# A change to a kernel

A Trainium2 kernel in raw Bass. Each change is traced through the code before it is run; then its result is given, and at the end why.

## The inputs

From the reference program:

~~~python
kernel_name = 'mk_xattn_seq_d1_seqx_r2_e61799'
_drawn_inputs = setup_inputs
def setup_inputs(seed: int=0):
    np.random.seed(seed)
    _w = jnp.asarray
    def _rec_inputs():
        import jax
        import jax.numpy as jnp
        _rk = jax.random.key(seed)
        x = -0.0003482 + 1 * jax.random.normal(jax.random.fold_in(_rk, 1), (2, 2048, 576), jnp.float32)
        _lenS = 2048 - jax.random.randint(jax.random.fold_in(_rk, 7), (2,), 0, max(1, 2048 // 4) + 1, jnp.int32)
        _lenS2 = 128 - jax.random.randint(jax.random.fold_in(_rk, 8), (2,), 0, max(1, 128 // 4) + 1, jnp.int32)
        _ctx_1152P = jax.random.normal(jax.random.fold_in(_rk, 11), (2, 16, 576), jnp.float32)
        _ctx_1152c = jax.random.dirichlet(jax.random.fold_in(_rk, 511), 0.3 * jnp.ones((16,), jnp.float32), (2, 128))
        _ctx_1152t = jnp.einsum('bsk,bkd->bsd', _ctx_1152c, _ctx_1152P)
        _ctx_1152t = _ctx_1152t * jax.lax.rsqrt(jnp.mean(jnp.square(_ctx_1152t)) + 1e-12) * 0.953939
        ctx_1152 = -0.000348611 + 1.00001 * (_ctx_1152t + 0.3 * jax.random.normal(jax.random.fold_in(_rk, 611), (2, 128, 576), jnp.float32))
        return (x, ctx_1152)
    x, ctx_1152 = _rec_inputs()
    def _L0_xattn_setup():
        import jax, jax.numpy as jnp
        import numpy as np
        HEADS = 16
        NUM_VIP = 136
        VIP_SCALE = 1.0
        def _heads(x, h):
            b, s, d = x.shape
            return x.reshape(b, s, h, d // h).transpose(0, 2, 1, 3)
        def _sdpa(q, k, v):
            scale = 1.0 / jnp.sqrt(jnp.asarray(q.shape[-1], q.dtype))
            scores = jnp.einsum('bhqd,bhkd->bhqk', q, k) * scale
            attn = jax.nn.softmax(scores, axis=-1)
            return jnp.einsum('bhqk,bhkd->bhqd', attn, v)
        key = jax.random.key(seed)
        ks = jax.random.split(key, 9)
        d = 576
        w = 0.02
        return {'hidden_states': jax.random.normal(ks[0], (2, 4096, d), jnp.float32), 'encoder_hidden_states': jax.random.normal(ks[1], (2, 286, d), jnp.float32), 'Wq': jax.random.normal(ks[2], (d, d), jnp.float32) * w, 'Wk': jax.random.normal(ks[3], (d, d), jnp.float32) * w, 'Wv': jax.random.normal(ks[4], (d, d), jnp.float32) * w, 'Wo': jax.random.normal(ks[5], (d, d), jnp.float32) * w, 'Wk_vip': jax.random.normal(ks[6], (d, d), jnp.float32) * w, 'Wv_vip': jax.random.normal(ks[7], (d, d), jnp.float32) * w, 'Wo_vip': jax.random.normal(ks[8], (d, d), jnp.float32) * w}
    _L0_xattn_all = _L0_xattn_setup()
    _L0_xattn_in = {k: v for k, v in _L0_xattn_all.items() if k in ('Wq', 'Wk', 'Wv', 'Wo', 'Wk_vip', 'Wv_vip', 'Wo_vip')}
    del _L0_xattn_all
    return {'x': x, 'ctx_1152': ctx_1152, 'L0_xattn_Wq': _L0_xattn_in['Wq'], 'L0_xattn_Wk': _L0_xattn_in['Wk'], 'L0_xattn_Wv': _L0_xattn_in['Wv'], 'L0_xattn_Wo': _L0_xattn_in['Wo'], 'L0_xattn_Wk_vip': _L0_xattn_in['Wk_vip'], 'L0_xattn_Wv_vip': _L0_xattn_in['Wv_vip'], 'L0_xattn_Wo_vip': _L0_xattn_in['Wo_vip']}
def setup_inputs(seed=0):
    import zlib
    import numpy as np
    out = dict(_drawn_inputs(seed))
    spreads = {}
    factors = {'L0_xattn_Wq': 3.091, 'L0_xattn_Wk': 5.936, 'L0_xattn_Wk_vip': 3.674}
    for name, (base, spread) in spreads.items():
        noise = np.random.default_rng([zlib.crc32(name.encode()), seed]).standard_normal(out[name].shape)
        drawn = base * np.exp(spread * noise) if base else spread * noise
        out[name] = jnp.asarray(drawn.astype(out[name].dtype))
    for name, factor in factors.items():
        out[name] = (out[name] * factor).astype(out[name].dtype)
    return out
~~~

## The kernel

This version passes the check below. Parts that the changes do not touch are left out, as marked.

~~~python
from contextlib import ExitStack
import numpy as np
import concourse.bass as bass
from concourse import mybir
F32 = mybir.dt.float32
F32R = mybir.dt.float32r
ALU = mybir.AluOpType
ACT = mybir.ActivationFunctionType
AX = mybir.AxisListType
NUM_VIP = 136
HEADS = 16
P = 128
TOK = 256
BLK = TOK // P
BATCHES = 2
PARTS = 3
CHUNKS = 5
SHARED = 4
# ... lines 19 to 22 left out
        rows = [head_dim * (PARTS * c + a) + d for a in range(PARTS) for d in range(head_dim)]
# ... lines 24 to 31 left out
def build(nc, dram, out):
    D = dram["wq"].shape[0]
    S = dram["x"].shape[1]
    HD = D // HEADS
    KEYS = dram["ctx"].shape[1] // BATCHES
    ENC = (KEYS - NUM_VIP) % KEYS
    VIP = KEYS - ENC
    STEPS = S // TOK
    FULL = D // P
    REST = D - FULL * P
    KC = FULL + 1
    HALF = D // 2
    SCALE = float(HD) ** -0.5
    _, SIZES = channel_order(HD)
    STARTS = [sum(SIZES[:c]) for c in range(CHUNKS)]
    WIDE = max(SIZES)
    LASTR = HD // SHARED
    QROWS = 3 * HD + 4
    MAXROW = 3 * HD
    TAIL = HD - 32
    ONB = HEADS * 32
    VIPCOL = ONB + 2 * HEADS * TAIL
    ONW = VIPCOL + HEADS * VIP
    PAIRS = HEADS // 2
    RING = 3
    assert REST == 64 == HEADS * TAIL and ONW == 6 * P and KEYS == P and HEADS * VIP == P
    assert HD + VIP + 2 <= VCOLS and QROWS <= P and sum(SIZES) == D
    def words(ap):
        return ap.bitcast(F32)
    with ExitStack() as ctx:
        def sem(name):
            return ctx.enter_context(nc.semaphore(name))
        def sb(name, shape, dt=F32, stack=ctx):
            return stack.enter_context(nc.sbuf_tensor(name, shape, dt))
        wq_hi = sb("wq_hi", [P, KC, D], F32R)
        wq_lo = sb("wq_lo", [P, KC, D], F32R)
        wo_hi = sb("wo_hi", [P, KC, D], F32R)
# ... lines 69 to 75 left out
        x_raw = sb("x_raw", [P, BATCHES, KC, TOK])
        x_hi = sb("x_hi", [P, KC, TOK], F32R)
        x_lo = sb("x_lo", [P, FULL, TOK], F32R)
        q_hi = sb("q_hi", [WIDE, CHUNKS, TOK], F32R)
        q_lo = sb("q_lo", [WIDE, CHUNKS, TOK], F32R)
        q_pack = sb("q_pack", [WIDE, BATCHES, HEADS, TOK], F32R)
        k_hi = q_pack[:, 1, 0:CHUNKS, :]
        k_lo = q_pack[:, 1, CHUNKS:2 * CHUNKS, :]
        neg_max = sb("neg_max", [P, BLK, 2, HEADS])
        nm_hi = sb("nm_hi", [2 * HEADS, TOK], F32R)
        nm_lo = sb("nm_lo", [2 * HEADS, TOK], F32R)
        r_sums = sb("r_sums", [P, BLK, HEADS, 2])
        with ExitStack() as early:
            def st(name, shape, dt=F32):
                return sb(name, shape, dt, early)
            raw_a = st("raw_a", [P, KC, D])
            ctx_t = st("ctx_t", [P, KC, BATCHES, KEYS])
            k_raw = st("k_raw", [WIDE, CHUNKS, BATCHES, KEYS])
            raw_c = st("raw_c", [P, KC, D])
            vv_t = st("vv_t", [P, KC, BATCHES, VIP])
            vv_diag = st("vv_diag", [P, BATCHES, KC, HEADS, VIP])
            raw_b = st("raw_b", [P, KC, D])
            mask_part = st("mask_part", [P, PARTS])
            mask_head = st("mask_head", [P, KC, HEADS])
            marks_raw = st("marks_raw", [4, KEYS])
            marks = st("marks", [4, KEYS], F32R)
            v_const = st("v_const", [KEYS, VCOLS - HD])
        probs = sb("probs", [P, RING, 2, TOK])
        o_norm = sb("o_norm", [P, BLK, ONW])
        ot_hi = sb("ot_hi", [P, BLK, 6, P], F32R)
# ... lines 106 to 120 stand in the diff
            sem(n) for n in ("xhi_rdy", "xlo_rdy", "q_ps", "qhi_rdy", "qlo_rdy", "guide_ps", "guide_max", "nmt_ps",
                             "nmhi_rdy", "nmlo_rdy", "s_ps", "p_rdy", "pv_ps", "sums_rdy", "on_rdy", "ot_ps",
                             "othi_rdy", "otlo_rdy", "y_ps", "y_rdy", "res_in", "y_out"))
        def ps(name, shape):
            return ctx.enter_context(nc.psum_tensor(name, shape, F32))
        s_bank = [ps(f"s_bank{i}", [P, 2, TOK]) for i in range(2)]
        v_bank = [ps(f"v_bank{t}", [P, PAIRS, VCOLS]) for t in range(BLK)]
        q_bank = [ps(f"q_bank{i}", [P, 512]) for i in range(2)]
# ... lines 129 to 142 stand in the diff
        y_dst = out.rearrange("b (j t p) e -> b j p t e", t=BLK, p=P)
# ... lines 144 to 154 stand in the diff
            return (j, 0) if b == 1 else (j - 1, 1)
        def has_last(j, b):
            return b == 1 or not (isinstance(j, int) and j == 0)
        END = (STEPS - 1, BATCHES - 1)
        @block.sync
        def _(sp):
            def load_x(j, b):
                src = x_src[BATCHES * j + b] if isinstance(j, int) else x_src[bass.ds(BATCHES * j + b, 1)].rearrange("o c n -> (o c) n")
                sp.dma_start(x_raw[:, b, 0:FULL, :], src[0:FULL * P].rearrange("(c p) n -> p c n", p=P)).then_inc(x_in[b], 16)
                for half in range(2):
# ... lines 165 to 187 stand in the diff
                reach(sp, y_rdy, 4 * (BATCHES * j + b))
                src = r_src[b, j] if isinstance(j, int) else r_src[b, bass.ds(j, 1)].rearrange("o p t e -> (o p) t e")
                sp.dma_start(resid[:], src).then_inc(res_in, 16)
            def store(j, b):
                sp.wait_ge(y_rdy, 4 * (BATCHES * j + b + 1))
                dst = y_dst[b, j] if isinstance(j, int) else y_dst[b, bass.ds(j, 1)].rearrange("o p t e -> (o p) t e")
                sp.dma_start(dst, y[:]).then_inc(y_out, 16)
            def unit(j, b, last):
                u = BATCHES * j + b
                if not last:
                    sp.wait_ge(xlo_rdy, u + 1)
# ... lines 199 to 201 left out
                nj, nb = next_unit(j, b)
                if not (last and b == 1):
                    pack(nj, nb)
                    bring_max(nj, nb)
                if has_last(j, b):
                    store(*last_unit(j, b))
            def load(name, dst, landed, twice=False):
                w = dram[name]
# ... lines 210 to 231 stand in the diff
                for a in range(PARTS):
                    sp.dma_start(words(k_pack[row:row + HD, a:a + PARTS * (CHUNKS - 1) + 1:PARTS].rearrange("p h b k -> p h (b k)")),
                                 words(src[a * HD:(a + 1) * HD, :, :])).then_inc(kpacked, 16)
                sp.dma_start(words(k_pack[row:row + HD, HEADS - 1].rearrange("p b k -> p (b k)")),
                             words(src[PARTS * HD:PARTS * HD + LASTR, 0:SHARED, :])).then_inc(kpacked, 16)
# ... lines 237 to 247 stand in the diff
            steps(sp, step)
            load_residual(*END)
            store(*END)
            sp.wait_ge(y_out, 16 * BATCHES * STEPS)
        @block.tensor
        def _(pe):
# ... lines 254 to 261 stand in the diff
                    pe.wait_ge(qlo_rdy, CHUNKS * u + c - 1)
                m, at, bank = SIZES[c], STARTS[c], q_bank[c % 2]
                terms = []
                for kk in range(FULL):
                    terms += [(wq_hi, x_hi, kk, P), (wq_hi, x_lo, kk, P), (wq_lo, x_hi, kk, P)]
                terms += [(wq_hi, x_hi, FULL, P), (wq_lo, x_hi, FULL, REST)]
                for n, (w, x, kk, k) in enumerate(terms):
                    mm = pe.matmul(bank[0:m, 0:TOK], w[0:k, kk, at:at + m], x[0:k, kk, :],
                                   start=(n == 0), stop=(n == len(terms) - 1))
                mm.then_inc(q_ps, 1)
# ... lines 272 to 279 stand in the diff
                    pe.wait_ge(guide_max, JOBS * u + i - 1)
                bank = q_bank[(i + 1) % 2]
# ... lines 282 to 288 stand in the diff
            def turn_max(j, b):
                u = BATCHES * j + b
                pe.wait_ge(guide_max, JOBS * (u + 1))
                reach(pe, p_rdy, PAIRS * u - 1)
                for t in range(BLK):
                    mm = pe.transpose(s_bank[0][0:2 * HEADS, 0, t * P:(t + 1) * P],
                                      neg_max[:, t].rearrange("p g h -> p (g h)"), ident[:])
                mm.then_inc(nmt_ps, 1)
            def scores(j, b, k):
                u = BATCHES * j + b
                if k == 0:
                    pe.wait_ge(packed[b], 16 * PACKS * (j + 1))
                    pe.wait_ge(max_in[b], 16 * MAXES * (j + 1))
                reach(pe, p_rdy, PAIRS * u + k - 1)
                for a in range(2):
                    mm = pe.matmul(s_bank[k % 2][:, a, :], k_pack[:, 2 * k + a, b, :], q_pack[0:QROWS, b, 2 * k + a, :],
                                   start=True, stop=True)
                mm.then_inc(s_ps, 1)
            def values(j, b, k):
                u = BATCHES * j + b
                pe.wait_ge(p_rdy, PAIRS * u + k + 1)
                if k % (PAIRS // 2) == 0:
                    reach(pe, on_rdy, 2 * BLK * u + BLK * (k // (PAIRS // 2)))
                for t in range(BLK):
                    for a in range(2):
                        h = 2 * k + a
                        mm = pe.matmul(v_bank[t][:, h % PAIRS, :], probs[:, k % RING, a, t * P:(t + 1) * P],
                                       v_ext[:, b, h, :], start=True, stop=True)
                mm.then_inc(pv_ps, 1)
            def turn_o(j, b, t):
                u = BATCHES * j + b
                pe.wait_ge(on_rdy, 2 * BLK * u + BLK + t + 1)
                for half, chunks in enumerate((range(4), range(4, 6))):
                    if isinstance(u, int) and u == 0 and t == 0:
                        pe.wait_ge(vwlo_rdy, 3 + half)
                    elif t == 0:
                        reach(pe, y_rdy, 4 * u - 1 + half)
                    else:
                        pe.wait_ge(otlo_rdy, 4 * u + 1 + half)
                    for c in chunks:
# ... lines 329 to 335 stand in the diff
                    pe.wait_ge(vwlo_rdy, 4)
                if t == 0:
                    pe.wait_ge(otlo_rdy, 4 * u + 3 + n)
                else:
                    pe.wait_ge(y_rdy, 4 * u + 1 + n)
                cols = slice(n * HALF, (n + 1) * HALF)
                terms = []
                for c in range(FULL):
                    terms += [(ot_hi, wo_hi[:, c, cols], c, P), (ot_lo, wo_hi[:, c, cols], c, P), (ot_hi, wo_lo[:, c, cols], c, P)]
                terms += [(ot_hi, wo_hi[:, FULL, cols], FULL, P), (ot_hi, wo_lo[0:REST, FULL, cols], FULL, REST)]
# ... lines 346 to 380 stand in the diff
                values(j, b, 5)
                next_guide(4)
                next_guide(5)
                last_output(1)
                next_guide(6)
                next_guide(7)
                scores(j, b, 7)
# ... lines 388 to 409 stand in the diff
                for kk in range(KC):
# ... lines 411 to 424 stand in the diff
                    pe.wait_ge(ld_wov, 32)
                    pe.wait_ge(v_rdy, 2)
                if b == 1:
                    pe.wait_ge(vwlo_rdy, n + 1)
                for e in range(KC):
# ... lines 430 to 440 stand in the diff
            pe.wait_ge(kdiag0_rdy, PARTS)
            pe.wait_ge(ld_wv, 32)
            for i in range(4):
# ... lines 444 to 456 stand in the diff
            def step(j, last):
                for b in range(BATCHES):
                    unit(j, b, last)
            steps(pe, step)
            for t in range(BLK):
                turn_o(*END, t)
            for t in range(BLK):
                for n in range(2):
# ... lines 465 to 471 stand in the diff
                                  v_const[:, None, :].to_broadcast([KEYS, BATCHES * HEADS, VCOLS - HD])).then_inc(vext_const, 1)
            pool.wait_ge(kraw_rdy, CHUNKS)
# ... lines 474 to 479 stand in the diff
                    m = size(e)
                    nc.gpsimd.tensor_tensor(vv_diag[0:m, b, e], vv_t[0:m, e, b, None, :].to_broadcast([m, HEADS, VIP]),
# ... lines 482 to 487 stand in the diff
                u = BATCHES * j + b
                act.wait_ge(x_in[b], 48 * (j + 1))
                reach(act, q_ps, CHUNKS * u)
                nc.scalar.copy(x_hi[:], x_raw[:, b]).then_inc(xhi_rdy, 1)
            def queries(j, b, c):
                u = BATCHES * j + b
                act.wait_ge(q_ps, CHUNKS * u + c + 1)
                if c == 0:
                    reach(act, guide_ps, JOBS * u)
                    reach(act, packed[1 - b], 16 * PACKS * (j + b))
                nc.scalar.copy(q_hi[0:SIZES[c], c, :], q_bank[c % 2][0:SIZES[c], 0:TOK]).then_inc(qhi_rdy, 1)
# ... lines 499 to 503 left out
            def exponentials(j, b, k):
                u = BATCHES * j + b
                act.wait_ge(s_ps, PAIRS * u + k + 1)
                reach(act, pv_ps, PAIRS * u + k + 1 - RING)
                nc.scalar.activation(probs[:, k % RING], s_bank[k % 2][:], ACT.Exp, scale=SCALE).then_inc(p_rdy, 1)
            def turned(j, b, t, half):
                u = BATCHES * j + b
                act.wait_ge(ot_ps, 4 * u + 2 * t + half + 1)
                reach(act, y_ps, 4 * u - 2 + 2 * t)
                a, z = (0, 4) if half == 0 else (4, 6)
                nc.scalar.copy(ot_hi[:, t, a:z], o_bank[half][:, 0:(z - a) * P].rearrange("p (c n) -> p c n", n=P)).then_inc(othi_rdy, 1)
            def vip_weights(b, n):
                act.wait_ge(vw_ps, 2 * b + n + 1)
                nc.scalar.copy(vw_hi[:, b, n * HALF:(n + 1) * HALF], o_bank[n][:, 0:HALF]).then_inc(vwhi_rdy, 1)
# ... lines 518 to 552 stand in the diff
            for b in range(BATCHES):
                for n in range(2):
# ... lines 555 to 562 stand in the diff
                    unit(j, b, last)
            steps(act, step)
            for t in range(BLK):
                turned(*END, t, 0)
# ... lines 567 to 578 stand in the diff
                nc.vector.tensor_tensor(q_lo[0:SIZES[c], c, :], q_bank[c % 2][0:SIZES[c], 0:TOK], q_hi[0:SIZES[c], c, :],
                                        ALU.subtract).then_inc(qlo_rdy, 1)
            def maximum(j, b, i):
                u = BATCHES * j + b
                c, t = i // BLK, i % BLK
                dve.wait_ge(guide_ps, JOBS * u + i + 1)
# ... lines 585 to 587 left out
                bank = q_bank[(i + 1) % 2][:, 0:heads * KEYS].rearrange("p (h k) -> p h k", k=KEYS)
# ... lines 589 to 595 left out
            def divide(j, b, half, t):
# ... lines 597 to 603 left out
                bank = v_bank[t]
# ... lines 605 to 616 left out
            def turned(j, b, t, half):
                u = BATCHES * j + b
                dve.wait_ge(othi_rdy, 4 * u + 2 * t + half + 1)
                if half == 0:
                    nc.vector.tensor_tensor(ot_lo[:, t, 0:4], o_bank[0][:].rearrange("p (c n) -> p c n", n=P),
                                            ot_hi[:, t, 0:4], ALU.subtract).then_inc(otlo_rdy, 1)
                else:
                    nc.vector.tensor_tensor(ot_lo[:, t, 5], o_bank[1][:, P:2 * P], ot_hi[:, t, 5], ALU.subtract)
                    nc.vector.tensor_tensor(ot_hi[REST:P, t, 4], o_bank[1][REST:P, 0:P], ot_hi[REST:P, t, 4],
                                            ALU.subtract).then_inc(otlo_rdy, 1)
            def output(j, b, t, n):
                u = BATCHES * j + b
                dve.wait_ge(y_ps, 4 * u + 2 * t + n + 1)
                if t == 0 and n == 0:
                    dve.wait_ge(res_in, 16 * (u + 1))
                    reach(dve, y_out, 16 * u)
                cols = slice(n * HALF, (n + 1) * HALF)
                nc.vector.tensor_tensor(y[:, t, cols], o_bank[n][:, 0:HALF], resid[:, t, cols], ALU.add).then_inc(y_rdy, 1)
            def unit(j, b, last):
                nj, nb = next_unit(j, b)
                more = not (last and b == 1)
                before = has_last(j, b)
                def last_output(g):
                    if before:
                        output(*last_unit(j, b), g // 2, g % 2)
                    else:
                        vip_weights(g // 2, g % 2)
                def next_maximum(i):
                    if more:
                        maximum(nj, nb, i)
                for k in range(CHUNKS):
                    if more:
                        queries(nj, nb, k)
# ... lines 650 to 693 stand in the diff
            for c in range(CHUNKS):
                queries(0, 0, c)
                if c < PARTS:
                    nc.vector.tensor_scalar(k_diag[:, 0, :, c, :], k_raw[:, :, 0, :], mask_part[0:WIDE, c:c + 1],
                                            None, ALU.mult).then_inc(kdiag0_rdy, 1)
# ... lines 699 to 705 stand in the diff
            nc.vector.tensor_copy(vv_t[0:REST, FULL], v_flat[0][0:REST, n:n + BATCHES * VIP].rearrange("p (b k) -> p b k", b=BATCHES)).then_inc(vv_rdy, 1)
            def step(j, last):
                for b in range(BATCHES):
                    unit(j, b, last)
            steps(dve, step)
# ... lines 711 to 716 left out
def kernel(x, ctx_1152, L0_xattn_Wq, L0_xattn_Wk, L0_xattn_Wv, L0_xattn_Wo, L0_xattn_Wk_vip, L0_xattn_Wv_vip,
# ... lines 718 to 720 left out
    x, ctx = np.asarray(x), np.asarray(ctx_1152)
    B, S, D = x.shape
    keys = ctx.shape[1]
# ... lines 724 to 728 left out
    def turned(w, rows=slice(None), cols=slice(None)):
        return c(np.asarray(w).T[rows][:, cols])
# ... lines 731 to 759 left out
    dram = {n: nc.dram_tensor(f"in_{n}", a.shape, F32, kind="ExternalInput").ap() for n, a in arrays.items()}
# ... lines 761 to 764 left out
~~~

## The check

Each version is built for the chip and then run in the instruction-level simulator with its race detector on. The run must end, and the outputs must be finite and agree with the reference within bounds. A version can fail by a data race, a semaphore race, a deadlock, NaN or inf, wrong values, a read of memory that it has not written, or a refusal by the build. The simulator fills memory that was never written with NaN and refuses most reads of bytes that still belong to an earlier tile.

## Change 1, to the kernel above

~~~diff
--- before.py
+++ after.py
@@ -106,15 +106,18 @@
         ot_lo = sb("ot_lo", [P, BLK, 6, P], F32R)
         resid = sb("resid", [P, BLK, D])
         y = sb("y", [P, BLK, D])
-        (ld_ctx, ld_wk, ld_wkv, ld_wv, ld_wvv, ld_wov, ld_wo, ld_wq, ld_small, vext_zero, vext_const, k_ps, kraw_rdy,
-         khi_rdy, klo_rdy, marks_rdy, kpacked, kdiag0_rdy, kdiag1_rdy, kraw_zero, v_ps, v_rdy, vv_ps, vv_rdy, diag_rdy, vw_ps, vwhi_rdy,
-         vwlo_rdy, wqhi_rdy, wqlo_rdy, wohi_rdy, wolo_rdy) = (
-            sem(n) for n in ("ld_ctx", "ld_wk", "ld_wkv", "ld_wv", "ld_wvv", "ld_wov", "ld_wo", "ld_wq", "ld_small",
-                             "vext_zero", "vext_const", "k_ps", "kraw_rdy", "khi_rdy", "klo_rdy", "marks_rdy",
-                             "kpacked", "kdiag0_rdy", "kdiag1_rdy", "kraw_zero", "v_ps", "v_rdy", "vv_ps", "vv_rdy", "diag_rdy", "vw_ps",
-                             "vwhi_rdy", "vwlo_rdy", "wqhi_rdy", "wqlo_rdy", "wohi_rdy", "wolo_rdy"))
+        ld_keys = [sem(f"ld_keys{kk}") for kk in range(KC)]
+        (ld_wkv, ld_wv, ld_wvv, ld_wov, ld_wo, ld_wq, ld_small, vext_zero, vext_const, k_ps, kraw_rdy,
+         khi_rdy, klo_rdy, marks_rdy, kpacked, kdiag0_rdy, kdiag1_rdy, kraw_zero, v_ps, v_rdy, vv_ps, vv_rdy,
+         diag_rdy, vw_ps, vwhi_rdy, vwlo_rdy, wqhi_rdy, wqlo_rdy, wohi_rdy, wolo_rdy) = (
+            sem(n) for n in ("ld_wkv", "ld_wv", "ld_wvv", "ld_wov", "ld_wo", "ld_wq", "ld_small", "vext_zero",
+                             "vext_const", "k_ps", "kraw_rdy", "khi_rdy", "klo_rdy", "marks_rdy", "kpacked",
+                             "kdiag0_rdy", "kdiag1_rdy", "kraw_zero", "v_ps", "v_rdy", "vv_ps", "vv_rdy",
+                             "diag_rdy", "vw_ps", "vwhi_rdy", "vwlo_rdy", "wqhi_rdy", "wqlo_rdy", "wohi_rdy",
+                             "wolo_rdy"))
         x_in = [sem(f"x_in{b}") for b in range(BATCHES)]
         packed = [sem(f"packed{b}") for b in range(BATCHES)]
+        last_packed = [sem(f"last_packed{b}") for b in range(BATCHES)]
         max_in = [sem(f"max_in{b}") for b in range(BATCHES)]
         (xhi_rdy, xlo_rdy, q_ps, qhi_rdy, qlo_rdy, guide_ps, guide_max, nmt_ps, nmhi_rdy, nmlo_rdy, s_ps, p_rdy,
          pv_ps, sums_rdy, on_rdy, ot_ps, othi_rdy, otlo_rdy, y_ps, y_rdy, res_in, y_out) = (
@@ -129,14 +132,17 @@
         o_bank = [ps(f"o_bank{i}", [P, 512]) for i in range(2)]
         v_flat = [bank[:].rearrange("p h n -> p (h n)") for bank in v_bank]
         s_flat = [bank[:].rearrange("p a n -> p (a n)") for bank in s_bank]
+        key_bank = [q_bank[0], q_bank[1], o_bank[0], o_bank[1], v_flat[0]]
         value_bank = [o_bank[0][:], o_bank[1][:], s_flat[0], s_flat[1]]
         block = ctx.enter_context(nc.Block())
         def size(kk):
             return P if kk < FULL else REST
         SMALLS = 5
         KPACKS = 3 * (PARTS + 1) + 1
-        PACKS = 3 * (PARTS + 1)
-        MAXES = 4
+        PACKS = 3 * PARTS
+        MAXES = 2
+        OUTER = 3
+        WQ_PIECES = ((0, 2), (2, 4), (4, KC))
         JOBS = CHUNKS * BLK
         x_src = dram["xt"]
         r_src = dram["x"].rearrange("b (j t p) e -> b j p t e", t=BLK, p=P)
@@ -144,11 +150,11 @@
         def reach(eng, s, count):
             if not (isinstance(count, int) and count <= 0):
                 eng.wait_ge(s, count)
-        def steps(eng, first_last_and_between):
-            first_last_and_between(0, False)
+        def steps(eng, step):
+            step(0, False)
             with eng.Fori(1, STEPS - 1) as j:
-                first_last_and_between(j, False)
-            first_last_and_between(STEPS - 1, True)
+                step(j, False)
+            step(STEPS - 1, True)
         def next_unit(j, b):
             return (j, 1) if b == 0 else (j + 1, 0)
         def last_unit(j, b):
@@ -165,23 +171,23 @@
                     sp.dma_start(x_raw[half * REST:(half + 1) * REST, b, FULL, :], src[FULL * P:D]).then_inc(x_in[b], 16)
             def pack(j, b):
                 u = BATCHES * j + b
+                sp.wait_ge(qhi_rdy, CHUNKS * u + SHARED)
+                sp.wait_ge(qlo_rdy, CHUNKS * u + SHARED)
+                for row, src in ((0, q_hi), (2 * HD, q_hi), (HD, q_lo)):
+                    sp.dma_start(words(q_pack[row:row + HD, b, HEADS - 1, :]),
+                                 words(src[PARTS * HD:PARTS * HD + LASTR, 0:SHARED, :])).then_inc(last_packed[b], 16)
                 sp.wait_ge(qhi_rdy, CHUNKS * (u + 1))
+                sp.wait_ge(qlo_rdy, CHUNKS * (u + 1))
                 for row, src in ((0, q_hi), (2 * HD, q_hi), (HD, q_lo)):
-                    if row == HD:
-                        sp.wait_ge(qlo_rdy, CHUNKS * (u + 1))
                     for a in range(PARTS):
                         sp.dma_start(words(q_pack[row:row + HD, b, a:a + PARTS * (CHUNKS - 1) + 1:PARTS, :]),
                                      words(src[a * HD:(a + 1) * HD, :, :])).then_inc(packed[b], 16)
-                    sp.dma_start(words(q_pack[row:row + HD, b, HEADS - 1, :]),
-                                 words(src[PARTS * HD:PARTS * HD + LASTR, 0:SHARED, :])).then_inc(packed[b], 16)
             def bring_max(j, b):
                 u = BATCHES * j + b
                 sp.wait_ge(nmhi_rdy, u + 1)
+                sp.dma_start(words(q_pack[MAXROW:MAXROW + 2, b, :, :]), words(nm_hi[:])).then_inc(max_in[b], 16)
                 sp.wait_ge(nmlo_rdy, u + 1)
-                for r in range(4):
-                    src, g = (nm_hi, nm_lo)[r // 2], r % 2
-                    sp.dma_start(words(q_pack[MAXROW + r:MAXROW + r + 1, b, :, :]),
-                                 words(src[g * HEADS:(g + 1) * HEADS, :])).then_inc(max_in[b], 16)
+                sp.dma_start(words(q_pack[MAXROW + 2:MAXROW + 4, b, :, :]), words(nm_lo[:])).then_inc(max_in[b], 16)
             def load_residual(j, b):
                 if isinstance(j, int) and j == 0 and b == 0:
                     sp.wait_ge(wolo_rdy, 1)
@@ -210,22 +216,23 @@
                 sp.dma_start(dst[:, 0:FULL, :], w[0:FULL * P, :].rearrange("(c p) n -> p c n", p=P)).then_inc(landed, 16)
                 for half in range(1 + twice):
                     sp.dma_start(dst[half * REST:(half + 1) * REST, FULL, :], w[FULL * P:D, :]).then_inc(landed, 16)
-            load("ctx", ctx_t[:].rearrange("p c b k -> p c (b k)"), ld_ctx)
-            load("wk", raw_a, ld_wk)
+            for kk in range(KC):
+                rows, at = size(kk), kk * P
+                sp.dma_start(ctx_t[0:rows, kk].rearrange("p b k -> p (b k)"), dram["ctx"][at:at + rows, :]).then_inc(ld_keys[kk], 16)
+                sp.dma_start(raw_a[0:rows, kk], dram["wk"][at:at + rows, :]).then_inc(ld_keys[kk], 16)
             load("wkv", raw_b, ld_wkv)
+            load_x(0, 0)
             load("wq", raw_c, ld_wq, twice=True)
-            load_x(0, 0)
             sp.dma_start(mask_part[:], dram["mask_part"]).then_inc(ld_small, 16)
             sp.dma_start(mask_head[:], dram["mask_head"]).then_inc(ld_small, 16)
             sp.dma_start(marks_raw[:], dram["marks"]).then_inc(ld_small, 16)
             sp.dma_start(ident[:], dram["ident"]).then_inc(ld_small, 16)
             sp.dma_start(v_const[:], dram["v_const"]).then_inc(ld_small, 16)
-            sp.wait_ge(wqhi_rdy, 1)
-            sp.wait_ge(wqlo_rdy, 1)
+            sp.wait_ge(wqhi_rdy, len(WQ_PIECES))
+            sp.wait_ge(wqlo_rdy, len(WQ_PIECES))
             load("wv", raw_c, ld_wv)
             sp.wait_ge(k_ps, CHUNKS)
             load("wvv", raw_a, ld_wvv)
-            load("wov", raw_b, ld_wov)
             sp.wait_ge(khi_rdy, 1)
             sp.wait_ge(klo_rdy, 1)
             for row, src in ((0, k_hi), (HD, k_hi), (2 * HD, k_lo)):
@@ -237,11 +244,12 @@
             sp.wait_ge(marks_rdy, 1)
             sp.dma_start(words(k_pack[MAXROW:MAXROW + 4].rearrange("p h b k -> p (h b) k")),
                          words(marks[:])[:, None, :].to_broadcast([4, HEADS * BATCHES, KEYS])).then_inc(kpacked, 16)
-            sp.wait_ge(v_ps, 4)
-            load("wo", raw_c, ld_wo, twice=True)
+            load("wov", raw_b, ld_wov)
             load_x(0, 1)
             pack(0, 0)
             bring_max(0, 0)
+            sp.wait_ge(v_ps, 4)
+            load("wo", raw_c, ld_wo, twice=True)
             def step(j, last):
                 for b in range(BATCHES):
                     unit(j, b, last)
@@ -254,8 +262,7 @@
             def queries(j, b, c):
                 u = BATCHES * j + b
                 if c == 0:
-                    sp_wait = xlo_rdy
-                    pe.wait_ge(sp_wait, u + 1)
+                    pe.wait_ge(xlo_rdy, u + 1)
                 if c < 2:
                     reach(pe, guide_max, JOBS * u)
                 else:
@@ -272,8 +279,6 @@
             def guide(j, b, i):
                 u = BATCHES * j + b
                 c, t = i // BLK, i % BLK
-                if i == 0:
-                    pe.wait_ge(qhi_rdy, CHUNKS * (u + 1))
                 if i < 2:
                     pe.wait_ge(qlo_rdy, CHUNKS * u + 4 + i)
                 else:
@@ -282,7 +287,7 @@
                 mm = pe.matmul(bank[:, 0:PARTS * KEYS], q_hi[0:SIZES[c], c, t * P:(t + 1) * P],
                                k_diag[0:SIZES[c], b, c, :, :], start=True, stop=True)
                 if c == CHUNKS - 1:
-                    pe.wait_ge(packed[b], 16 * PACKS * (j + 1))
+                    pe.wait_ge(last_packed[b], 16 * 3 * (j + 1))
                     mm = pe.matmul(bank[:, PARTS * KEYS:512], q_pack[0:MAXROW, b, HEADS - 1, t * P:(t + 1) * P],
                                    k_pack[0:MAXROW, HEADS - 1, b, :], start=True, stop=True)
                 mm.then_inc(guide_ps, 1)
@@ -329,7 +334,7 @@
                         mm = pe.transpose(o_bank[half][:, (c % 4) * P:(c % 4 + 1) * P],
                                           o_norm[:, t, c * P:(c + 1) * P], ident[:])
                     mm.then_inc(ot_ps, 1)
-            def output(j, b, t, n):
+            def output(j, b, t, n, between=None):
                 u = BATCHES * j + b
                 if isinstance(u, int) and u == 0 and t == 0 and n == 0:
                     pe.wait_ge(wolo_rdy, 1)
@@ -346,35 +351,49 @@
                 terms += [(ot_hi, vw_hi[:, b, cols], 5, P), (ot_lo, vw_hi[:, b, cols], 5, P), (ot_hi, vw_lo[:, b, cols], 5, P)]
                 for i, (o, w, c, k) in enumerate(terms):
                     mm = pe.matmul(o_bank[n][:, 0:HALF], o[0:k, t, c, :], w, start=(i == 0), stop=(i == len(terms) - 1))
+                    if between is not None and i == len(terms) // 2:
+                        between()
                 mm.then_inc(y_ps, 1)
             def unit(j, b, last):
                 nj, nb = next_unit(j, b)
                 more, before = not (last and b == 1), has_last(j, b)
-                def last_output(g):
+                def last_output(g, between=None):
                     if before:
-                        output(*last_unit(j, b), g // 2, g % 2)
+                        output(*last_unit(j, b), g // 2, g % 2, between)
                     else:
                         vip_weights(g // 2, g % 2)
+                        if between is not None:
+                            between()
+                def last_turn(t):
+                    if before:
+                        turn_o(*last_unit(j, b), t)
+                def next_queries(c):
+                    if more:
+                        queries(nj, nb, c)
                 def next_guide(i):
                     if more:
                         guide(nj, nb, i)
-                for k in range(CHUNKS):
-                    if more and k == 0:
-                        queries(nj, nb, 0)
+                next_queries(0)
+                last_turn(0)
+                scores(j, b, 0)
+                scores(j, b, 1)
+                next_queries(1)
+                values(j, b, 0)
+                last_turn(1)
+                values(j, b, 1)
+                for k in (2, 3):
                     scores(j, b, k)
-                    if before and k < BLK:
-                        turn_o(*last_unit(j, b), k)
-                    if more and k > 0:
-                        queries(nj, nb, k)
-                    if k >= 1:
-                        values(j, b, k - 1)
+                    next_queries(k)
+                    values(j, b, k)
+                scores(j, b, 4)
+                next_queries(4)
+                scores(j, b, 5)
                 if more and b == 0 and isinstance(j, int) and j == 0:
                     pe.wait_ge(kdiag1_rdy, PARTS)
-                scores(j, b, 5)
+                next_guide(0)
+                values(j, b, 4)
+                next_guide(1)
                 last_output(0)
-                next_guide(0)
-                next_guide(1)
-                values(j, b, 4)
                 next_guide(2)
                 next_guide(3)
                 scores(j, b, 6)
@@ -388,22 +407,21 @@
                 values(j, b, 6)
                 next_guide(8)
                 next_guide(9)
-                last_output(2)
+                values(j, b, 7)
                 if more:
-                    turn_max(nj, nb)
-                values(j, b, 7)
+                    last_output(2, between=lambda: turn_max(nj, nb))
+                else:
+                    last_output(2)
                 last_output(3)
-            def keys(c):
-                m, at, bank = SIZES[c], STARTS[c], q_bank[c % 2]
-                if c >= 2:
-                    pe.wait_ge(kraw_rdy, c - 1)
+            def text_keys(c, kk):
+                m, at = SIZES[c], STARTS[c]
+                pe.matmul(key_bank[c][0:m, 0:BATCHES * ENC], raw_a[0:size(kk), kk, at:at + m],
+                          ctx_t[0:size(kk), kk, :, 0:ENC], start=(kk == 0), stop=(kk == KC - 1))
+            def vip_keys(c):
+                m, at = SIZES[c], STARTS[c]
+                n = BATCHES * VIP
                 for kk in range(KC):
-                    pe.matmul(bank[0:m, 0:BATCHES * KEYS], raw_a[0:size(kk), kk, at:at + m],
-                              ctx_t[0:size(kk), kk, :, :], start=(kk == 0), stop=(kk == KC - 1))
-                if c == 0:
-                    pe.wait_ge(ld_wkv, 32)
-                for kk in range(KC):
-                    mm = pe.matmul(bank[0:m, BATCHES * KEYS:BATCHES * (KEYS + VIP)], raw_b[0:size(kk), kk, at:at + m],
+                    mm = pe.matmul(v_flat[1][0:m, c * n:(c + 1) * n], raw_b[0:size(kk), kk, at:at + m],
                                    ctx_t[0:size(kk), kk, :, ENC:KEYS], start=(kk == 0), stop=(kk == KC - 1))
                 mm.then_inc(k_ps, 1)
             def text_values(b, n):
@@ -411,14 +429,15 @@
                     mm = pe.matmul(value_bank[2 * b + n][0:ENC, 0:HALF], ctx_t[0:size(kk), kk, b, 0:ENC],
                                    raw_c[0:size(kk), kk, n * HALF:(n + 1) * HALF], start=(kk == 0), stop=(kk == KC - 1))
                 mm.then_inc(v_ps, 1)
-            def vip_values():
-                pe.wait_ge(ld_wvv, 32)
+            def vip_values(e):
+                if e == 0:
+                    pe.wait_ge(ld_wvv, 32)
                 n = BATCHES * VIP
-                for e in range(KC):
-                    for kk in range(KC):
-                        mm = pe.matmul(v_flat[0][0:size(e), e * n:(e + 1) * n], raw_a[0:size(kk), kk, e * P:e * P + size(e)],
-                                       ctx_t[0:size(kk), kk, :, ENC:KEYS], start=(kk == 0), stop=(kk == KC - 1))
-                mm.then_inc(vv_ps, 1)
+                for kk in range(KC):
+                    mm = pe.matmul(v_flat[0][0:size(e), e * n:(e + 1) * n], raw_a[0:size(kk), kk, e * P:e * P + size(e)],
+                                   ctx_t[0:size(kk), kk, :, ENC:KEYS], start=(kk == 0), stop=(kk == KC - 1))
+                if e == KC - 1:
+                    mm.then_inc(vv_ps, 1)
             def vip_weights(b, n):
                 if b == 0 and n == 0:
                     pe.wait_ge(diag_rdy, BATCHES * KC)
@@ -430,11 +449,19 @@
                     mm = pe.matmul(o_bank[n][:, 0:HALF], vv_diag[0:size(e), b, e, :, :],
                                    raw_b[0:size(e), e, n * HALF:(n + 1) * HALF], start=(e == 0), stop=(e == KC - 1))
                 mm.then_inc(vw_ps, 1)
-            pe.wait_ge(ld_ctx, 32)
-            pe.wait_ge(ld_wk, 32)
+            for kk in range(OUTER):
+                pe.wait_ge(ld_keys[kk], 32)
+                for c in range(CHUNKS):
+                    text_keys(c, kk)
+            for kk in range(OUTER, KC):
+                pe.wait_ge(ld_keys[kk], 32)
             for c in range(CHUNKS):
-                keys(c)
-            pe.wait_ge(wqlo_rdy, 1)
+                for kk in range(OUTER, KC):
+                    text_keys(c, kk)
+                if c == 0:
+                    pe.wait_ge(ld_wkv, 32)
+                vip_keys(c)
+            pe.wait_ge(wqlo_rdy, len(WQ_PIECES))
             pe.wait_ge(kraw_rdy, CHUNKS)
             for c in range(CHUNKS):
                 queries(0, 0, c)
@@ -444,13 +471,14 @@
                 guide(0, 0, 2 * i)
                 guide(0, 0, 2 * i + 1)
                 text_values(i // 2, i % 2)
+                vip_values(i)
             pe.wait_ge(kpacked, 16 * KPACKS)
             guide(0, 0, 8)
             guide(0, 0, 9)
+            vip_values(KC - 1)
             pe.wait_ge(ld_small, 16 * SMALLS)
             pe.wait_ge(v_rdy, 3)
             turn_max(0, 0)
-            vip_values()
             pe.wait_ge(v_rdy, 4)
             pe.wait_ge(vext_const, 1)
             pe.wait_ge(vv_rdy, 2)
@@ -465,7 +493,14 @@
                     output(*END, t, n)
         @block.gpsimd
         def _(pool):
+            def split_x(j, b):
+                u = BATCHES * j + b
+                pool.wait_ge(xhi_rdy, u + 1)
+                nc.gpsimd.tensor_tensor(x_lo[:], x_raw[:, b, 0:FULL], x_hi[:, 0:FULL], ALU.subtract)
+                nc.gpsimd.tensor_tensor(x_hi[REST:P, FULL], x_raw[REST:P, b, FULL], x_hi[REST:P, FULL],
+                                        ALU.subtract).then_inc(xlo_rdy, 1)
             nc.gpsimd.memset(v_ext[:], 0.0).then_inc(vext_zero, 1)
+            split_x(0, 0)
             pool.wait_ge(ld_small, 16 * SMALLS)
             pool.wait_ge(vext_zero, 1)
             nc.gpsimd.tensor_copy(v_ext[:, :, :, HD:VCOLS].rearrange("p b h n -> p (b h) n"),
@@ -474,6 +509,7 @@
             for a in range(PARTS):
                 nc.gpsimd.tensor_scalar(k_diag[:, 1, :, a, :], k_raw[:, :, 1, :], mask_part[0:WIDE, a:a + 1],
                                         None, ALU.mult).then_inc(kdiag1_rdy, 1)
+            split_x(0, 1)
             pool.wait_ge(vv_rdy, 2)
             for b in range(BATCHES):
                 for e in range(KC):
@@ -482,6 +518,11 @@
                                             mask_head[0:m, e, :, None].to_broadcast([m, HEADS, VIP]), ALU.mult).then_inc(diag_rdy, 1)
             pool.wait_ge(wohi_rdy, 1)
             nc.gpsimd.tensor_tensor(wo_lo[:], raw_c[:], wo_hi[:], ALU.subtract).then_inc(wolo_rdy, 1)
+            def step(j, last):
+                for b in range(BATCHES):
+                    if not last:
+                        split_x(j + 1, b)
+            steps(pool, step)
         @block.scalar
         def _(act):
             def split_x(j, b):
@@ -518,35 +559,49 @@
             def unit(j, b, last):
                 nj, nb = next_unit(j, b)
                 more = not (last and b == 1)
-                for k in range(PAIRS):
-                    if more and k == 0:
-                        queries(nj, nb, 0)
+                before = has_last(j, b)
+                def next_queries(c):
+                    if more:
+                        queries(nj, nb, c)
+                def last_turned(t):
+                    if before:
+                        turned(*last_unit(j, b), t, 0)
+                        turned(*last_unit(j, b), t, 1)
+                next_queries(0)
+                last_turned(0)
+                exponentials(j, b, 0)
+                exponentials(j, b, 1)
+                next_queries(1)
+                last_turned(1)
+                for k in (2, 3, 4):
                     exponentials(j, b, k)
-                    if has_last(j, b) and k < BLK:
-                        turned(*last_unit(j, b), k, 0)
-                        turned(*last_unit(j, b), k, 1)
-                    if more and 0 < k < CHUNKS:
-                        queries(nj, nb, k)
-                    if not last and k == CHUNKS:
-                        split_x(j + 1, b)
-                    if not has_last(j, b):
-                        if k == 2:
-                            act.wait_ge(ld_wo, 48)
-                            nc.scalar.copy(wo_hi[:], raw_c[:]).then_inc(wohi_rdy, 1)
-                        if k >= CHUNKS:
-                            vip_weights((k - CHUNKS) // 2, (k - CHUNKS) % 2)
+                    next_queries(k)
+                exponentials(j, b, 5)
+                if not last:
+                    split_x(j + 1, b)
+                if not before:
+                    act.wait_ge(ld_wo, 48)
+                    nc.scalar.copy(wo_hi[:], raw_c[:]).then_inc(wohi_rdy, 1)
+                    vip_weights(0, 0)
+                exponentials(j, b, 6)
+                if not before:
+                    vip_weights(0, 1)
+                exponentials(j, b, 7)
+                if not before:
+                    vip_weights(1, 0)
                 if more:
                     split_max(nj, nb)
-                if not has_last(j, b):
+                if not before:
                     vip_weights(1, 1)
                     act.wait_ge(wolo_rdy, 1)
+            split_x(0, 0)
             act.wait_ge(ld_wq, 48)
-            nc.scalar.copy(wq_hi[:], raw_c[:]).then_inc(wqhi_rdy, 1)
-            split_x(0, 0)
+            for lo, hi in WQ_PIECES:
+                nc.scalar.copy(wq_hi[:, lo:hi], raw_c[:, lo:hi]).then_inc(wqhi_rdy, 1)
+            act.wait_ge(kraw_rdy, CHUNKS)
+            nc.scalar.copy(k_hi, k_raw[:].rearrange("p c b k -> p c (b k)")).then_inc(khi_rdy, 1)
             act.wait_ge(ld_small, 16 * SMALLS)
             nc.scalar.copy(marks[:], marks_raw[:]).then_inc(marks_rdy, 1)
-            act.wait_ge(kraw_rdy, CHUNKS)
-            nc.scalar.copy(k_hi, k_raw[:].rearrange("p c b k -> p c (b k)")).then_inc(khi_rdy, 1)
             for c in range(CHUNKS):
                 queries(0, 0, c)
             act.wait_ge(vext_zero, 1)
@@ -555,8 +610,7 @@
                     act.wait_ge(v_ps, 2 * b + n + 1)
                     nc.scalar.copy(v_ext[0:ENC, b, n * PAIRS:(n + 1) * PAIRS, 0:HD],
                                    value_bank[2 * b + n][0:ENC, 0:HALF].rearrange("p (h d) -> p h d", d=HD)).then_inc(v_rdy, 1)
-                    if b == 1 and n == 0:
-                        split_x(0, 1)
+            split_x(0, 1)
             split_max(0, 0)
             def step(j, last):
                 for b in range(BATCHES):
@@ -567,12 +621,6 @@
                 turned(*END, t, 1)
         @block.vector
         def _(dve):
-            def split_x(j, b):
-                u = BATCHES * j + b
-                dve.wait_ge(xhi_rdy, u + 1)
-                nc.vector.tensor_tensor(x_lo[:], x_raw[:, b, 0:FULL], x_hi[:, 0:FULL], ALU.subtract)
-                nc.vector.tensor_tensor(x_hi[REST:P, FULL], x_raw[REST:P, b, FULL], x_hi[REST:P, FULL],
-                                        ALU.subtract).then_inc(xlo_rdy, 1)
             def queries(j, b, c):
                 u = BATCHES * j + b
                 dve.wait_ge(qhi_rdy, CHUNKS * u + c + 1)
@@ -650,44 +698,46 @@
                     if before and k < BLK:
                         turned(*last_unit(j, b), k, 0)
                         turned(*last_unit(j, b), k, 1)
-                for t in range(BLK):
-                    divide(j, b, 0, t)
+                    if k == 3:
+                        for t in range(BLK):
+                            divide(j, b, 0, t)
+                next_maximum(0)
+                next_maximum(1)
                 last_output(0)
-                for i in range(6):
+                for i in range(2, 6):
                     next_maximum(i)
                 last_output(1)
-                next_maximum(6)
-                next_maximum(7)
-                if not last:
-                    split_x(j + 1, b)
-                next_maximum(8)
-                next_maximum(9)
-                last_output(2)
+                for i in range(6, JOBS):
+                    next_maximum(i)
+                divide(j, b, 1, 0)
                 if more:
                     split_max(nj, nb)
-                divide(j, b, 1, 0)
                 divide(j, b, 1, 1)
+                last_output(2)
                 last_output(3)
             def keys(c):
                 dve.wait_ge(k_ps, c + 1)
-                bank = q_bank[c % 2][0:SIZES[c]]
-                nc.vector.tensor_copy(k_raw[0:SIZES[c], c, :, 0:ENC],
-                                      bank[:, 0:BATCHES * KEYS].rearrange("p (b k) -> p b k", b=BATCHES)[:, :, 0:ENC])
-                nc.vector.tensor_copy(k_raw[0:SIZES[c], c, :, ENC:KEYS],
-                                      bank[:, BATCHES * KEYS:BATCHES * (KEYS + VIP)].rearrange("p (b k) -> p b k", b=BATCHES)).then_inc(kraw_rdy, 1)
+                m, n = SIZES[c], BATCHES * VIP
+                nc.vector.tensor_copy(k_raw[0:m, c, :, 0:ENC],
+                                      key_bank[c][0:m, 0:BATCHES * ENC].rearrange("p (b k) -> p b k", b=BATCHES))
+                nc.vector.tensor_copy(k_raw[0:m, c, :, ENC:KEYS],
+                                      v_flat[1][0:m, c * n:(c + 1) * n].rearrange("p (b k) -> p b k", b=BATCHES)).then_inc(kraw_rdy, 1)
+            def split_wq(i):
+                dve.wait_ge(wqhi_rdy, i + 1)
+                lo, hi = WQ_PIECES[i]
+                nc.vector.tensor_tensor(wq_lo[:, lo:hi], raw_c[:, lo:hi], wq_hi[:, lo:hi], ALU.subtract).then_inc(wqlo_rdy, 1)
             def vip_weights(b, n):
                 dve.wait_ge(vwhi_rdy, 2 * b + n + 1)
                 nc.vector.tensor_tensor(vw_lo[:, b, n * HALF:(n + 1) * HALF], o_bank[n][:, 0:HALF],
                                         vw_hi[:, b, n * HALF:(n + 1) * HALF], ALU.subtract).then_inc(vwlo_rdy, 1)
             nc.vector.memset(k_raw[:, CHUNKS - 1], 0.0).then_inc(kraw_zero, 1)
             dve.wait_ge(kraw_zero, 1)
-            keys(0)
-            dve.wait_ge(wqhi_rdy, 1)
-            nc.vector.tensor_tensor(wq_lo[:], raw_c[:], wq_hi[:], ALU.subtract).then_inc(wqlo_rdy, 1)
-            keys(1)
-            split_x(0, 0)
-            for c in range(2, CHUNKS):
+            for c in range(CHUNKS - 1):
                 keys(c)
+            split_wq(0)
+            keys(CHUNKS - 1)
+            split_wq(1)
+            split_wq(2)
             dve.wait_ge(khi_rdy, 1)
             nc.vector.tensor_tensor(k_lo, k_raw[:].rearrange("p c b k -> p c (b k)"), k_hi, ALU.subtract).then_inc(klo_rdy, 1)
             dve.wait_ge(ld_small, 16 * SMALLS)
@@ -699,7 +749,6 @@
             for i in range(JOBS):
                 maximum(0, 0, i)
             split_max(0, 0)
-            split_x(0, 1)
             dve.wait_ge(vv_ps, 1)
             n = FULL * BATCHES * VIP
             nc.vector.tensor_copy(vv_t[:, 0:FULL], v_flat[0][:, 0:n].rearrange("p (c b k) -> p c b k", c=FULL, b=BATCHES)).then_inc(vv_rdy, 1)
~~~

### Trace

1. The hunks, in order.
- Semaphores: `ld_ctx`/`ld_wk` become `ld_keys[kk]`; `last_packed[b]` is added.
- Constants: `key_bank` (q0, q1, o0, o1, v0); `PACKS` 12→9, `MAXES` 4→2, `OUTER`, `WQ_PIECES`. `steps` is renamed inside only.
- SP: `pack` sends head 15 first; `bring_max` uses two DMAs; loads of ctx/wk go per chunk; wov and wo move later.
- PE: `guide` drops its `qhi_rdy` wait and waits on `last_packed`; `output` gets `between`; `unit` is reordered.
- PE prologue: `text_keys` writes `key_bank`, `vip_keys` writes `v_flat[1]`; `vip_values` is split over e.
- Pool: takes `split_x` (x_lo, x_hi rows 64–127) from DVE and gains a step loop.
- ACT: `unit` reordered; wq_hi in pieces; k_hi before marks; `split_x(0, 1)` later.
- DVE: `unit` reordered; `keys` reads `key_bank[c]` and `v_flat[1]`; `split_wq`.

2. `ld_keys[kk]`: two DMAs of 16 each, and `pe.wait_ge(ld_keys[kk], 32)` needs both whole. Rows `0:size(kk)` are loaded and read. Closes.

3. Head-15 pack. Sizes are HD=36, LASTR=9, chunks 117,117,117,117,108. The early DMAs read `src[108:117, 0:4]`, chunks 0–3, under `qhi_rdy` and `qlo_rdy` at 5u+4. Three DMAs give 48 per unit, and `guide` waits `16 * 3 * (j + 1)`: 48 at j=0, 96 at j=1. Can ACT overwrite q_hi while these DMAs read it, now that `packed` no longer counts them? `queries` at c=0 has `reach(act, guide_ps, JOBS * u)`, and the previous unit's guides 8 and 9 waited on `last_packed`. The main packs are 9 DMAs and `PACKS` is 9. Closes.

4. `bring_max`: nm_hi's 32 rows fill rows MAXROW and MAXROW+1 as 2×16 heads; nm_lo fills the next two. The old order r=0..3 was hi g0, hi g1, lo g0, lo g1, so the layout is equal. Each side keeps its partitions in dim 0, which the Trainium skill's SBUF page requires. Two increments match `MAXES = 2`.

5. `guide` without the `qhi_rdy` wait: guide 0 waits qlo 5u+4 and reuses q_bank[1], last used by query chunk 3. Guide 1 waits qlo 5u+5 and reuses q_bank[0], last used by chunk 4. Each q_lo subtraction waits for its `qhi_rdy`, so q_hi is ordered; chunk 4 is read only by guides 8 and 9. Closes.

6. `split_x` on Pool: SBUF operands only, legal for Pool. It waits `xhi_rdy` u+1. ACT's copy waits `q_ps` 5u, so the earlier readers of x_lo are done. The second subtraction alone increments; each Pool core works in order and an instruction completes only when all eight cores signal, so `xlo_rdy` covers the first too. Prologue order on Pool: `split_x(0, 0)`, `kdiag1`, `split_x(0, 1)`, diag, wo_lo, then steps for u=2 onward. In unit (0,0) ACT's `split_x(1, 0)` needs x_in[0]=96, issued by SP after `xlo_rdy` 1, and `q_ps` 10, whose queries need `xlo_rdy` 2; Pool supplies that before it waits `wohi_rdy`. No cycle.

7. Prologue text keys. Five accumulation groups are open together, one in each of five banks, so no `start` clears another's bits. Later writers of those banks follow `pe.wait_ge(kraw_rdy, CHUNKS)`. Closes for `key_bank`.

8. `vip_keys(c)` writes `v_flat[1][0:m, c * n:(c + 1) * n]` with n=16: columns 0–15, 16–31, 32–47, 48–63, 64–79. All five lie in one 2 KiB bank. Its increment is `k_ps` once per c. DVE `keys(c)` waits `k_ps` c+1, copies 240 columns of `key_bank[c]`, then reads `v_flat[1][0:m, c * n:(c + 1) * n]`. Does PE wait for that read before it writes the next slice?
The old `keys` had `if c >= 2: pe.wait_ge(kraw_rdy, c - 1)`; that line is gone. The loop is now `text_keys(c, 3)`, `text_keys(c, 4)`, one `ld_wkv` wait at c=0, `vip_keys(c)`. The next `kraw_rdy` wait on PE comes after the whole loop.
First trip: `vip_keys(0)` raises `k_ps` to 1, DVE starts `keys(0)`, and PE goes on to two matmuls of 240 columns and then five writes to columns 16–31 of v_flat[1]. DVE's copy of columns 0–15 of that bank is ordered against none of these. At c=2 DVE reads 32–47 while PE may write 48–63. At c=4 PE writes no more slices, and later use follows `kraw_rdy` 5.

9. Do disjoint columns save it? The Trainium skill's PSUM page says no: a TensorE write and a VectorE read of the same bank and 32-partition quadrant must not overlap, different addresses included, and the guard goes by bank and quadrant. Both sides use partitions 0–116, or 0–107 for chunk 4, hence shared quadrants. Each group's `start` touches only written-bits, so values would survive in order, but the conflict stands. DVE reaches the small read after a 240-column copy, while PE spends a similar stretch on its two text matmuls, so real overlap is plausible.

10. `vip_values(e)` in contrast raises `vv_ps` only at e=4, and DVE reads v_flat[0] after that. `text_values` reuses o_bank and s_flat after `kraw_rdy` 5, and `turn_max(0, 0)` waits `v_rdy` 3, covering s_flat[0]. These close.

11. Steady unit. `values(4)` needs `on_rdy` 4u+2; DVE divides half 0 at k==3 after `values(3)`, which PE issues before `scores(4)`. `exponentials(5)` needs `pv_ps` 8u+3, given by `values(2)`. `turn_max` inside `output(2)` writes s_bank[0] after `p_rdy` covers exponentials 0–6; `output(2)` accumulates in o_bank[0], another bank. In unit (0,0) PE's `vip_weights(1, 0)` needs `vwlo_rdy` 1, given by DVE's `last_output(0)`; ACT's `vip_weights(1, 0)` precedes `split_max` as on PE. No deadlock found.

12. Loads. raw_c takes wv after both wq counts reach 3, and wo after `v_ps` 4. raw_a takes wvv and raw_b takes wov after `k_ps` 5. Closes.

13. The one fault found is met in the prologue: PE writes to v_flat[1] unordered against DVE reads of the same bank, for c=0 to 3. No printed wait orders them on any schedule. The only doubt is whether the detector works by bank; the check's description names bank conflicts. The forecast is a PSUM bank race.

Verdict before the run: it fails with a data race (chance of passing: 19 in 100).

### Result

The version failed with a data race.

~~~text
PsumBankConflict: PSUM bank conflict (core 0): DVE READ(v_bank1) and the earlier PE WRITE(v_bank1) both use PSUM bank 3, partitions 0-31, and nothing orders them: the earlier instruction is PE instruction #28 and engine DVE is only synchronized with PE instructions through #22.
Prior Instruction I-376 :  PE Matmult out=[dt.float32@v_bank1_set+16:[[512, 117], [1, 16]]] in=[dt.float32@ctx_t_set+888:[[1280, 128], [128, 2], [1, 8]], dt.float32@raw_b_set+1845:[[2880, 128], [1, 117]]] start_tensor_calc=False stop_tensor_calc=False tile_size=(128, 128) tile_position=(0, 0) 
Current Instruction I-2756 : DVE TensorCopy out=[dt.float32@k_raw_set+120:[[1280, 117], [128, 2], [1, 8]]] in=[dt.float32@v_bank1_set:[[512, 117], [1, 16]]]  update:S[kraw_rdy]++1
~~~

## Trying a fix

Steps 8, 9 and 13 found this: PE #28 is `vip_keys(1)` at kk=3, writing `v_bank1` from column 16; DVE's `keys(0)` read knows PE only through #22, the end of `vip_keys(0)`. A repair must separate the banks; `key_bank[c]` has columns 240–255 free.

~~~diff
--- before.py
+++ after.py
@@ -420,7 +420,6 @@
             def vip_keys(c):
                 m, at = SIZES[c], STARTS[c]
-                n = BATCHES * VIP
                 for kk in range(KC):
-                    mm = pe.matmul(v_flat[1][0:m, c * n:(c + 1) * n], raw_b[0:size(kk), kk, at:at + m],
+                    mm = pe.matmul(key_bank[c][0:m, BATCHES * ENC:BATCHES * KEYS], raw_b[0:size(kk), kk, at:at + m],
                                    ctx_t[0:size(kk), kk, :, ENC:KEYS], start=(kk == 0), stop=(kk == KC - 1))
                 mm.then_inc(k_ps, 1)
@@ -718,9 +717,9 @@
             def keys(c):
                 dve.wait_ge(k_ps, c + 1)
-                m, n = SIZES[c], BATCHES * VIP
+                m = SIZES[c]
                 nc.vector.tensor_copy(k_raw[0:m, c, :, 0:ENC],
                                       key_bank[c][0:m, 0:BATCHES * ENC].rearrange("p (b k) -> p b k", b=BATCHES))
                 nc.vector.tensor_copy(k_raw[0:m, c, :, ENC:KEYS],
-                                      v_flat[1][0:m, c * n:(c + 1) * n].rearrange("p (b k) -> p b k", b=BATCHES)).then_inc(kraw_rdy, 1)
+                                      key_bank[c][0:m, BATCHES * ENC:BATCHES * KEYS].rearrange("p (b k) -> p b k", b=BATCHES)).then_inc(kraw_rdy, 1)
             def split_wq(i):
                 dve.wait_ge(wqhi_rdy, i + 1)
~~~

After `k_ps` reaches c+1, PE touches only later key banks until `kraw_rdy` 5, so each DVE read has its bank alone. Columns 240–255 fit in 512. The VIP group's `start` clears written-bits beside the text keys, but that text group is already complete and its data stays. The remaining risk is a second fault hidden behind this early stop, in the reordered units or the Pool split; the waits traced there close. Chance of passing: 85 in 100.

The patched version failed with a data race.

~~~text
RaceCondition: Serialization hazard (Pool instruction with Q7 core 4 reading SBUF partitions 64-79 then Pool instruction with Q7 core 0 reading SBUF partitions 64-79): the earlier instruction is Pool instruction #7 and engine Pool is only synchronized with Pool instructions through #4 when the current instruction issues; two Q7 cores both reading, or both writing, the same 16 SBUF partitions at the same time can corrupt data and hang the Pool engine (seen on trn2 hardware). Make the Pool engine wait for the earlier instruction's completion before it issues the current one.
Earlier instruction:
I-2224 :  PL TensorTensor wait:S[xhi_rdy]>=1 out=[dt.float32r@x_lo_set:[[1024, 128], [1, 1024]]] in=[dt.float32@x_raw_set:[[2560, 128], [1, 1024]], dt.float32r@x_hi_set:[[1280, 128], [1, 1024]]] op=AluOpType.subtract 
Current instruction:
[cut]
~~~

### A second try, on top of the first

The bank conflict no longer shows; it had hidden this Pool fault. Pool #7 is `split_x`'s first subtraction: 128 partitions from 0, so core 4 reads 64–79. The current instruction's text is cut, but core 0 on 64–79 fits the next subtraction, `x_hi[REST:P, FULL]`, starting at 64. Pool is synchronized only through its #4, and nothing waits between the two. Moving `split_x` from DVE to Pool set this off. The reverse order has the same slip: after the second subtraction, a Pool instruction starting at 0 puts cores 4–7 on partitions 64–127. Step 6 argued from completion, which holds back no later Pool instruction. A repair needs Pool to wait for its first subtraction before the second, and for its second before returning. Both waits inside `split_x` cover every call.

~~~diff
--- before.py
+++ after.py
@@ -116,4 +116,5 @@
                              "diag_rdy", "vw_ps", "vwhi_rdy", "vwlo_rdy", "wqhi_rdy", "wqlo_rdy", "wohi_rdy",
                              "wolo_rdy"))
+        x_split = sem("x_split")
         x_in = [sem(f"x_in{b}") for b in range(BATCHES)]
         packed = [sem(f"packed{b}") for b in range(BATCHES)]
@@ -496,7 +497,9 @@
                 u = BATCHES * j + b
                 pool.wait_ge(xhi_rdy, u + 1)
-                nc.gpsimd.tensor_tensor(x_lo[:], x_raw[:, b, 0:FULL], x_hi[:, 0:FULL], ALU.subtract)
+                nc.gpsimd.tensor_tensor(x_lo[:], x_raw[:, b, 0:FULL], x_hi[:, 0:FULL], ALU.subtract).then_inc(x_split, 1)
+                pool.wait_ge(x_split, u + 1)
                 nc.gpsimd.tensor_tensor(x_hi[REST:P, FULL], x_raw[REST:P, b, FULL], x_hi[REST:P, FULL],
                                         ALU.subtract).then_inc(xlo_rdy, 1)
+                pool.wait_ge(xlo_rdy, u + 1)
             nc.gpsimd.memset(v_ext[:], 0.0).then_inc(vext_zero, 1)
             split_x(0, 0)
~~~

Each call raises `x_split` and `xlo_rdy` once, in unit order, so both u+1 counts match and each wait needs only the Pool instruction before it: no cycle. Every other printed Pool operand starts at partition 0, so no other change of core assignment remains. One semaphore is added. The main risk is a later fault in the reordered units, which neither run may have reached. Chance of passing: 80 in 100.

The patched version passed the check.

The run confirms the version with both tries in it; the patched version was not run on a chip. It cures both faults and keeps the change, giving up the overlap of Pool's two subtractions and, in the prologue, of the second with the Pool instruction after it. The closing `xlo_rdy` wait was not tested alone, and in the step loop it repeats an order that `xhi_rdy` already carries. Try 2's "for its second before returning" is therefore stricter than the hazard asks: the completion has only to be ordered before the next Pool instruction that puts another core on those partitions. Try 1's "must separate the banks" is too strong: a wait would also do. Its "the waits traced there close" failed for the Pool split.

## Why change 1 failed

The Trainium skill's PSUM page forbids a TensorE write and a VectorE read in one bank and quadrant at once, whatever the columns. The removed `pe.wait_ge(kraw_rdy, c - 1)`, with q_bank alternating by `c % 2`, protected the old `keys`. On a chip an overlap raises `PSUM_COLLISION` and can return wrong data; nothing excludes it, though no chip run shows it.

The second fault has its own rule. The skill's GPSIMD page says that consecutive Pool instructions are no barrier between Q7 cores. The cores are counted from the operand's start partition, so a change of start from 0 to 64, or back, gives the same 16 partitions to another core. Two cores both reading or both writing them at once are a hazard on trn2 even where no element is shared. So the later instruction must be ordered after the completion of the earlier one, by a wait of its own, by one that already carries that order, or by an explicit drain. Before the change DVE ran both subtractions, and no Q7 core took part.

The trace in hindsight. Step 8 decided the first failure, by finding that the loop no longer waits on `kraw_rdy`; step 9 supplied the bank-and-quadrant rule. One clause is false: step 13 says that the check's description names bank conflicts, but the printed check lists a data race and does not mention banks. The forecast did not depend on it. The doubt in step 13 is settled: the detector works by bank and partitions, not by column.

Step 6 missed the second fault. It asked whether `xlo_rdy` covers the first Pool subtraction and treated each core's own order as enough, without asking which core serves partitions 64–127 in each instruction. The patched version passes with a wait after each subtraction. Step 9's timing estimate is not settled, since the report needs only missing order.

To carry over. When several small accumulation groups are packed into one PSUM bank and a per-group wait is dropped, check each VectorE or ScalarE read against every later TensorE write to that bank and quadrant, whatever the columns. When work moves to Pool, check also each pair of Pool instructions, consecutive or not, whose operands start at different partitions and share some: if different cores would both read, or both write, a shared group of 16, the second must be ordered after the completion of the first.
